# A change to a kernel

A Trainium2 kernel in raw Bass. Each change is traced through the code before it is run; then its result is given, and at the end why.

## The inputs

From the reference program:

~~~python
kernel_name = 'mk_seq_postln_d2_jaxref_r8_f2ff0c'
~~~

The reference program's inputs, by name, type and shape:

~~~text
L0_attn_x: float32 [2, 1024, 128]
L0_attn_Wq: float32 [128, 128]
L0_attn_bq: float32 [128]
L0_attn_Wk: float32 [128, 128]
L0_attn_bk: float32 [128]
L0_attn_Wv: float32 [128, 128]
L0_attn_bv: float32 [128]
L0_attn_Wo: float32 [128, 128]
L0_attn_bo: float32 [128]
L0_ffn_Wr: float32 [128, 8]
L0_ffn_br: float32 [8]
L0_ffn_W1: float32 [8, 128, 256]
L0_ffn_b1: float32 [8, 256]
L0_ffn_W2: float32 [8, 256, 128]
L0_ffn_b2: float32 [8, 128]
L1_attn_q_a: float32 [16, 128, 64]
L1_attn_q_b: float32 [16, 64, 8]
L1_attn_k_a: float32 [16, 128, 64]
L1_attn_k_b: float32 [16, 64, 8]
L1_attn_v_w: float32 [128, 128]
L1_attn_v_b: float32 [128]
L1_attn_o_w: float32 [128, 128]
L1_attn_o_b: float32 [128]
L1_ffn_q_w: float32 [128, 128]
L1_ffn_q_b: float32 [128]
L1_ffn_k_w: float32 [128, 64]
L1_ffn_k_b: float32 [64]
L1_ffn_v_w: float32 [128, 64]
L1_ffn_v_b: float32 [64]
L1_ffn_o_w: float32 [128, 128]
L1_ffn_o_b: float32 [128]
L1_ffn_router_w: float32 [128, 8]
L1_ffn_router_b: float32 [8]
L1_ffn_w1: float32 [8, 128, 256]
L1_ffn_b1: float32 [8, 256]
L1_ffn_w2: float32 [8, 256, 128]
L1_ffn_b2: float32 [8, 128]
~~~

## The kernel

This version passes the check below. Parts that the changes do not touch are left out, as marked.

~~~python
from contextlib import ExitStack
import concourse.bass as bass
from concourse import mybir
ALU = mybir.AluOpType
ACT = mybir.ActivationFunctionType
AX = mybir.AxisListType
F32 = mybir.dt.float32
BF16 = mybir.dt.bfloat16
U32 = mybir.dt.uint32
I32 = mybir.dt.int32
P = 128
B, S, D = 2, 1024, 128
T = B * S
NT = T // P
TB = S // P
H = 16
NH = B * H
E = 8
F = 2 * D
FB = F // P
CH = 512
# ... lines 22 to 29 stand in the diff
AHEAD = 2
FOURS = [range(h, h + 4) for h in range(0, H, 4)]
# ... lines 32 to 75 left out
ATTENTIONS = [Attention(0, 8, 8, True), Attention(1, 8, 8, True), Attention(2, 4, 4, False)]
# ... lines 77 to 102 left out
HEADS = [Head(g) for g in range(3 * NH)]
RUNS = (range(0, NH), range(NH, 3 * NH))
CHUNKS = [sum(hd.a.chunks for hd in HEADS[:g]) for g in range(3 * NH + 1)]
BATCHES = [sum(len(hd.a.batches) for hd in HEADS[:g]) for g in range(3 * NH + 1)]
GROUP = [sum(hd.ends_group for hd in HEADS[:g]) for g in range(3 * NH + 1)]
GROUPS = [[hd for hd in HEADS if GROUP[hd.g] == i] for i in range(GROUP[-1])]
# ... lines 109 to 124 left out
    return g, i - CHUNKS[g]
def at_head(g, k):
# ... lines 127 to 136 stand in the diff
def put(place, *steps):
    BETWEEN[place].extend(steps)
def put_attention_out(L, b, place, at=range(10)):
    c0, c1 = BY_SEQUENCE[b]
    k = 2 * L + 1
    at = [later(place, i) for i in at]
    put(at[0], ("aT", L, c0))
    put(at[1], ("aT", L, c1))
    if L == 2:
        put(at[2], ("mla", L, c0))
        put(at[3], ("mla", L, c1))
        return at[4]
    put(at[2], ("proj", L, c0))
    put(at[3], ("proj", L, c1), ("stats", k, c0))
    put(at[4], ("stats", k, c1))
    put(at[5], ("root", k, (c0, c1)))
    put(at[6], ("norm", k, c0), ("norm", k, c1))
# ... lines 154 to 164 stand in the diff
        return later(place, every * n)
    put(at(0), ("qk", i))
# ... lines 167 to 174 left out
def put_stores(L, b, g, at_once, first=0):
# ... lines 176 to 181 left out
def put_norm(k, chunks, place, every=1):
    for c in chunks:
        put(place, ("stats", k, c))
    put(later(place, every), ("root", k, tuple(chunks)))
    for c in chunks:
        put(later(place, 2 * every), ("norm", k, c))
    return later(place, 3 * every)
put_stores(0, 1, put_stores(0, 0, 0, [], first=2), [])
for c, g in enumerate((4, 6, 8, 10)):
    put(at_head(g, 1), ("bias", 0, c))
# ... lines 192 to 209 stand in the diff
put_stores(1, 1, 38, [2, 1])
place = put_attention_out(1, 0, at_head(49, 1))
put_qkv(2, 0, place)
place = put_qkv(2, 1, later(place, 3))
put_stores(2, 0, later(place, 1)[1] + 1, [2, 1])
place = put_attention_out(1, 1, at_head(65, 1), (0, 2, 4, 6, 8, 10, 12, 15, 17, 19))
# ... lines 216 to 229 stand in the diff
ROOT_OF = {(step[1], c): i + 1 for i, step in enumerate(ROOTS) for c in step[2]}
NORM_OF = {step[1:]: i + 1 for i, step in enumerate(NORMS)}
# ... lines 232 to 238 left out
def build(nc, inp, out):
    ctx = ExitStack()
    with ctx:
        def sb(name, shape, dt=F32):
            return ctx.enter_context(nc.sbuf_tensor(name, shape, dt))
        sems = {}
        def sem(name):
            if name not in sems:
                sems[name] = ctx.enter_context(nc.semaphore(name))
# ... lines 248 to 253 stand in the diff
        acc = sb("acc", [P, NT, D])
        parts = [sb("q_parts", [P, PARTS, T], BF16), sb("k_parts", [P, PARTS, T], BF16)]
        rest = sb("rest", [P, 4, CH])
        qk = sb("qk", [P, RING, 2, S], BF16)
        v_all = [sb("v8", [P, NH, TB, 9]), sb("v4", [P, NH, TB, 5])]
        v_heads = [sb("v_head8", [P, RING, TB, Q]), sb("v_head4", [P, RING, TB, Q])]
        probs = sb("probs", [P, 9, CH])
        sums = sb("sums", [P, 2, CH])
# ... lines 262 to 271 left out
        aT = sb("aT", [P, T])
        hidden = probs[:, 0:4, :].rearrange("p (m f) c -> p m f c", f=FB)
# ... lines 274 to 277 left out
        logits = sb("logits", [P, NT, E])
        top = sb("top", [P, NT, E])
        top_at = sb("top_at", [P, NT, E], U32)
        top_f = sb("top_f", [P, NT, 2])
        small = sb("small", [P, 6, NT])
# ... lines 283 to 288 stand in the diff
        ident16 = sb("ident16", [P, P], BF16)
        mask16 = sb("mask16", [P, 4, P], BF16)
        w_sb = {n: sb("sb_" + n, list(ap.shape)) for n, (ap, _) in inp.items()
# ... lines 292 to 296 left out
        bank = [ctx.enter_context(nc.psum_tensor(f"bank{i}", [P, CH], F32)) for i in range(8)]
# ... lines 298 to 300 left out
        Y = [bank[5], bank[6]]
        SHARED = bank[7]
# ... lines 303 to 318 left out
        def loaded(eng, g):
            eng.wait_ge(sem(f"loaded_{g}"), 16 * sum(len(pieces(n)) for n in groups[g]))
        def ge(eng, name, value):
            if value > 0:
                eng.wait_ge(sem(name), value)
        def taken(eng, *step):
# ... lines 325 to 330 stand in the diff
            if a.layer == 1:
# ... lines 332 to 336 left out
        def tokens(c):
            return slice(CH * c, CH * (c + 1))
        def tiles(c):
            return slice(TPC * c, TPC * (c + 1))
        def of_sequence(b):
            return slice(TB * b, TB * (b + 1))
# ... lines 343 to 345 left out
        def bcast(ap):
            return ap.unsqueeze(2).to_broadcast([P, TB, E])
# ... lines 348 to 350 left out
        def _(sp):
# ... lines 352 to 389 left out
            def between(place):
                for kind, *which in BETWEEN[place]:
                    if kind == "store":
                        store_part(*which)
            def head(run, g):
# ... lines 395 to 397 left out
                if g + 1 < run.stop:
# ... lines 399 to 404 stand in the diff
                if c == 0:
                    for piece in load("attn0"):
                        load_weight(*piece)
            sp.wait_ge(sem("constants"), CONSTANTS)
            for row in (QUERY_ROWS, P // 2 + QUERY_ROWS):
                sp.dma_start(qk[row:row + PARTS, :, 1, :], qk[96:96 + PARTS, :, 1, :]).then_inc(sem("ones"), 16)
            sp.wait_ge(sem("ones"), 32)
# ... lines 412 to 416 left out
                store_part(0, 0, 1, p)
            load_max(0)
# ... lines 419 to 428 stand in the diff
            for g in RUNS[1][0:AHEAD + 1]:
# ... lines 430 to 432 left out
            for g in RUNS[1]:
                head(RUNS[1], g)
# ... lines 435 to 440 stand in the diff
                             ).then_inc(sem("stored"), 16)
            sp.wait_ge(sem("stored"), 16 * NCH)
        @block.gpsimd
        def _(pool):
            made = [0]
            linked = [0]
            def link(ins):
                linked[0] += 1
                ins.then_inc(sem("gpsimd_chain"), 1)
                pool.wait_ge(sem("gpsimd_chain"), linked[0])
            def constant(ins):
                made[0] += 1
                ins.then_inc(sem("constants"), 1)
# ... lines 454 to 460 left out
            constant(nc.gpsimd.affine_select(out=ident16[:], in_=ident16[:], compare_op=ALU.not_equal, fill=1.0, base=0,
                                             pattern=[[-1, P]], channel_multiplier=1))
            constant(nc.gpsimd.affine_select(out=mask16[:], in_=mask16[:], compare_op=ALU.is_ge, fill=LOWEST, base=0,
                                             pattern=[[0, 4], [-1, P]], channel_multiplier=1))
# ... lines 465 to 467 left out
            for v in v_all:
                constant(nc.gpsimd.memset(v[:, :, :, 0:1], 1.0))
# ... lines 470 to 479 stand in the diff
                wd = ATTENTIONS[L].width
# ... lines 481 to 483 left out
            def between(place):
                for kind, *which in BETWEEN[place]:
                    if kind == "bias":
                        L, c = which
                        if L == 0:
                            loaded(pool, "attn0")
                            pool.wait_ge(sem(f"loaded_x{c}"), 16)
                        else:
                            loaded(pool, "attn1")
                            pool.wait_ge(sem("normed"), NORM_OF[(2, c)])
                        nc.gpsimd.tensor_tensor(x_plus[:, tiles(c), :], x[:, tiles(c), :],
                                                w_sb[f"bo{L}"][:].unsqueeze(1).to_broadcast([P, TPC, D]), ALU.add
                                                ).then_inc(sem("biased"), 1)
                    if kind == "third":
                        L, c, w = item_of(which[0])
                        third(which[0], L, w, tokens(c))
                    if kind == "root":
                        k, chunks = which
                        group = slice(TPC * chunks[0], TPC * (chunks[-1] + 1))
                        pool.wait_ge(sem("var"), STATS_OF[(k, chunks[-1])])
                        link(nc.gpsimd.tensor_scalar(rstd[:, group], mean_var[:, group, 1], LN_EPS, None, ALU.add))
                        nc.gpsimd.tensor_tensor(rstd[:, group], rstd[:, group], minus_half[:, group], ALU.pow
# ... lines 506 to 517 stand in the diff
                ge(pool, "pv", BATCHES[max(g - RING + 1, 0)])
                if a.layer == 0 and hd.n == 0:
                    pool.wait_ge(sem("v_first"), NCH)
# ... lines 521 to 558 left out
                pool.wait_ge(sem("probs"), CHUNKS[g] + c + 1)
# ... lines 560 to 579 left out
            for f, run in enumerate(RUNS):
                for g in run[0:AHEAD]:
                    take_v(g)
                for g in run[0:AHEAD]:
                    split_max(g)
# ... lines 585 to 593 stand in the diff
                for c in chunks:
                    act.wait_ge(sem("xT_ps"), c + 1)
                    nc.scalar.activation(xT[:, tokens(c)], bank[c % 2][:], ACT.Copy).then_inc(sem("xT_first"), 1)
            def second(i, L, w, t):
# ... lines 598 to 602 left out
                nc.scalar.activation(parts[w][0:wd, 1, t], rest[0:wd, i % 4, :], ACT.Copy).then_inc(sem("part2"), 1)
# ... lines 604 to 619 left out
            def between(place):
                for step in BETWEEN[place]:
                    kind, *which = step
                    if kind == "aT":
                        L, c = which
                        full(act, step)
                        nc.scalar.activation(aT[0:ATTENTIONS[L].width, tokens(c)], SHARED[0:ATTENTIONS[L].width, :],
                                             ACT.Copy).then_inc(sem("taken"), 1)
                    if kind == "mla":
                        full(act, step)
                        nc.scalar.activation(xT[:, tokens(which[1])], SHARED[:], ACT.Identity,
                                             bias=w_sb["bo2"][:, 0:1]).then_inc(sem("taken"), 1)
# ... lines 632 to 637 stand in the diff
                        full(act, step)
                        nc.scalar.activation(w_eff[w][:, columns], SHARED[:, columns], ACT.Copy
                                             ).then_inc(sem("taken"), 1)
                    if kind == "gateT":
                        full(act, step)
                        nc.scalar.activation(gateT[:, tokens(which[1])], SHARED[0:E, :], ACT.Copy
                                             ).then_inc(sem("taken"), 1)
# ... lines 645 to 648 left out
                                             ).then_inc(sem("taken"), 1)
# ... lines 650 to 666 left out
                        nc.scalar.activation(into, into, ACT.Exp).then_inc(sem("route_exp"), 1)
# ... lines 668 to 672 left out
                act.wait_ge(sem("pv"), BATCHES[GROUPS[i][-1].g + 1])
                ge(act, "out", i - 1)
                nc.scalar.activation(sums[:, i % 2, :], SUM[:], ACT.Copy).then_inc(sem("sums"), 1)
            def take_out(i):
                a = GROUPS[i][0].a
                act.wait_ge(sem("out"), i + 1)
                ge(act, "total", ADDS[max(i - 1, 0)])
                nc.scalar.activation(by_quarter[:, i % 2, :, :, 0:a.group * a.dv],
                                     SHARED[:].rearrange("p (t g c) -> p t g c", t=4, g=4)[:, :, :, 0:a.group * a.dv],
                                     ACT.Copy).then_inc(sem("by_quarter"), 1)
# ... lines 683 to 691 left out
                                             scale=hd.a.scale).then_inc(sem("probs"), 1)
# ... lines 693 to 701 left out
            def experts(f, last):
                def hid(m):
                    at = UNITS * f + m
                    act.wait_ge(sem("hid_ps"), at + 1)
# ... lines 706 to 720 stand in the diff
                    between(at_unit(f, m, 0))
                    between(at_unit(f, m, 1))
            act.wait_ge(sem("identity"), 2)
            nc.scalar.activation(sums[:, 0, 0:1], ident[:, 0:1], ACT.Copy).then_inc(sem("table"), 1)
# ... lines 725 to 733 left out
        def _(dve):
            linked = [0]
            def link(ins):
                linked[0] += 1
                ins.then_inc(sem("vector_chain"), 1)
                dve.wait_ge(sem("vector_chain"), linked[0])
            def v_out(a, c, ps):
                bv = qkv_weights(a)[3]
                for t in range(TPC):
                    tile = TPC * c + t
                    ins = nc.vector.tensor_tensor(
# ... lines 745 to 788 left out
            def normalise(i):
                first = GROUPS[i][0]
                a, G, h = first.a, first.a.group, first.h
                o = total[:, i % 2, :, 0:G * a.dv].rearrange("p t (g d) -> p t g d", g=G)
                dve.wait_ge(sem("total"), ADDS[i + 1])
                nc.vector.reciprocal(den_inv[:, i % 2, :, 0:G], o[:, :, :, 0]).then_inc(sem("normalised"), 1)
                dve.wait_ge(sem("normalised"), 2 * i + 1)
                nc.vector.tensor_tensor(
                    a_tok[:, of_sequence(first.b), a.hd * h:a.hd * (h + G)].rearrange("p t (g d) -> p t g d", g=G),
                    o[:, :, :, 1:a.dv], den_inv[:, i % 2, :, 0:G].unsqueeze(3).to_broadcast([P, TB, G, a.hd]),
                    ALU.mult).then_inc(sem("normalised"), 1)
# ... lines 800 to 814 left out
                return found
# ... lines 816 to 822 stand in the diff
                    link(nc.vector.tensor_tensor(x_plus[:, t, :], x[:, t, :], acc[:, t, :], ALU.add))
# ... lines 824 to 851 left out
                                        ).then_inc(sem("taken"), 1)
# ... lines 853 to 864 left out
            def picked(s):
                link(nc.vector.tensor_copy(top_f[:, s, :], top_at[:, s, 0:2]))
                for i in range(2):
                    ins = nc.vector.tensor_tensor(pick[:, i, s], iota[:].unsqueeze(1).to_broadcast([P, TB, E]),
                                                  bcast(top_f[:, s, i]), ALU.is_equal)
                link(ins)
            def route_weights(f, b):
                s = of_sequence(b)
                w1, w2, tmp, inv = (small[:, i, s] for i in (1, 2, 3, 4))
                dve.wait_ge(sem("route_exp"), B * f + b + 1)
                if f == 0:
# ... lines 876 to 882 stand in the diff
                    link(nc.vector.tensor_tensor(logits[:, s, :], logits[:, s, :], bcast(inv), ALU.mult))
                    top_two(b)
                    picked(s)
                    link(nc.vector.tensor_tensor(tmp, top[:, s, 0], top[:, s, 1], ALU.add))
# ... lines 887 to 893 stand in the diff
                    if kind == "proj":
# ... lines 895 to 898 left out
                        nc.vector.tensor_tensor(x_plus[:, t, :], SHARED[:].rearrange("p (t d) -> p t d", d=D),
                                                x_plus[:, t, :], ALU.add).then_inc(sem("taken"), 1)
# ... lines 901 to 914 left out
                    if kind == "route_top":
# ... lines 916 to 921 stand in the diff
                        full(dve, step)
                        v_out(ATTENTIONS[L], c, SHARED).then_inc(sem("taken"), 1)
            def rests(place):
                for kind, *which in BETWEEN[place]:
                    if kind == "qk":
# ... lines 927 to 949 stand in the diff
            qkv_first()
            dve.wait_ge(sem("constants"), CONSTANTS)
# ... lines 952 to 960 left out
        def _(pe):
            mm = nc.tensor.matmul
            tenant = ["", 0]
            def move_in(name, value):
                ge(pe, *tenant)
                tenant[:] = [name, value]
# ... lines 967 to 1043 left out
                pe.wait_ge(sem("probs"), CHUNKS[g] + a.batches[k][-1] + 1)
# ... lines 1045 to 1055 left out
                ins.then_inc(sem("pv"), 1)
            def turn_sums(i):
                pe.wait_ge(sem("sums"), i + 1)
                move_in("by_quarter", i + 1)
                for t in range(4):
                    ins = nc.tensor.transpose(SHARED[:, P * t:P * (t + 1)], sums[:, i % 2, P * t:P * (t + 1)], ident[:])
                ins.then_inc(sem("out"), 1)
            def between(place):
                for step in BETWEEN[place]:
# ... lines 1065 to 1108 left out
                        pe.wait_ge(sem("gate"), B * f + c // CB + 1)
# ... lines 1110 to 1126 left out
                        ins = mm(SHARED[0:a.width, :], qkv_weights(a)[w], xT[:, tokens(c)], start=True, stop=True)
                    if kind == "v":
# ... lines 1129 to 1134 stand in the diff
                        loaded(pe, "low_rank")
                        move_in("taken", TAKEN[step])
# ... lines 1137 to 1140 left out
            def head(run, g, asked):
                hd = HEADS[g]
                for k, batch in enumerate(hd.a.batches):
# ... lines 1144 to 1157 left out
                    between(at_head(g, k))
# ... lines 1159 to 1184 stand in the diff
                    between(at_unit(f, m, 0))
# ... lines 1186 to 1189 left out
            pe.wait_ge(sem("constants"), CONSTANTS)
            for f, run in enumerate(RUNS):
# ... lines 1192 to 1201 left out
                    asked = head(run, g, asked)
# ... lines 1203 to 1209 stand in the diff
    from concourse import mybir as _mybir
# ... lines 1211 to 1214 left out
    arrays, inp = {}, {}
# ... lines 1216 to 1218 left out
        inp[name] = (nc.dram_tensor("in_" + name, a.shape, _mybir.dt.from_np(a.dtype), kind="ExternalInput").ap(), group)
# ... lines 1220 to 1261 left out
~~~

## The check

Each version is built for the chip and then run in the instruction-level simulator with its race detector on. The run must end, and the outputs must be finite and agree with the reference within bounds. A version can fail by a data race, a semaphore race, a deadlock, NaN or inf, wrong values, a read of memory that it has not written, or a refusal by the build. The simulator fills memory that was never written with NaN and refuses most reads of bytes that still belong to an earlier tile.

## Change 1, to the kernel above

~~~diff
--- before.py
+++ after.py
@@ -22,8 +22,12 @@
 NCH = T // CH
 TPC = CH // P
 CB = NCH // B
-UNITS = NCH * E
 BY_SEQUENCE = ((0, 1), (2, 3))
+TOP = 2
+BLOCKS = (TOP * S + E * (P - 1)) // P
+BLOCK_UNITS = -(-BLOCKS // TPC)
+UNITS = BLOCK_UNITS + CB * E
+IN_FRONT = 6
 PARTS = 3
 RING = 4
 QUERY_ROWS = 61
@@ -127,10 +131,20 @@
     return (0, g, k) if g < NH else (2, g, k)
 def at_unit(f, m, half):
     return (1 + 2 * f, m, half)
+def units_places(f):
+    return ([at_unit(f, -1, i) for i in range(IN_FRONT)]
+            + [at_unit(f, m, half) for m in range(UNITS) for half in range(2)])
+def blocks_of(m):
+    return range(TPC * m, min(TPC * (m + 1), BLOCKS))
+def blocks_in(f, m):
+    mine = [len(blocks_of(i)) for i in range(m % 2, BLOCK_UNITS, 2)]
+    return f * sum(mine) + sum(mine[:m // 2 + 1])
+def dense_unit(m):
+    return CB + (m - BLOCK_UNITS) // E, (m - BLOCK_UNITS) % E
 PLACES = ([at_head(g, k) for g in RUNS[0] for k in range(2)]
-          + [at_unit(0, m, half) for m in range(UNITS) for half in range(2)]
+          + units_places(0)
           + [at_head(g, k) for g in RUNS[1] for k in range(len(HEADS[g].a.batches))]
-          + [at_unit(1, m, half) for m in range(UNITS) for half in range(2)])
+          + units_places(1))
 BETWEEN = {place: [] for place in PLACES}
 def later(place, by):
     return PLACES[PLACES.index(place) + by]
@@ -154,11 +168,17 @@
     put(at[7], ("xT", k, c0))
     put(at[8], ("xT", k, c1))
     return at[9]
-def put_routing(f, b, place, at=range(9)):
-    c0, c1 = BY_SEQUENCE[b]
-    for i, step in zip(at, (("logits", f, b), ("route_top", f, b), ("route_exp", f, b), ("route_weights", f, b),
-                            ("route_gate", f, b), ("gateT", f, c0), ("gateT", f, c1), ("gb", f, c0), ("gb", f, c1))):
+def put_routing(f, b, place, at):
+    for i, step in zip(at, ("logits", "route_top", "route_exp", "route_weights", "route_gate")):
+        put(later(place, i), (step, f, b))
+def put_gate_sums(f, b, place, at=range(4)):
+    for i, step in zip(at, [(kind, f, c) for c in BY_SEQUENCE[b] for kind in ("gateT", "gb")]):
         put(later(place, i), step)
+def put_places_of_tokens(f, place, at, each):
+    for i, step in zip(at, ("ranks", "blocks", "slots", "biases")):
+        put(later(place, i), (step, f))
+    for i in range(TOP * TB):
+        put(later(place, at[2] + 1 + i // each), ("scatter", f, i))
 def put_qkv(L, c, place, every=1):
     i = item(L, c, 0)
     def at(n):
@@ -192,18 +212,26 @@
 for w in range(2):
     for quarter in range(4):
         put(at_head(13 + 2 * w + quarter // 2, quarter % 2), ("eff", w, quarter))
-put_routing(0, 0, put_attention_out(0, 0, at_head(17, 1), (0, 1, 2, 4, 5, 7, 8, 10, 11, 12)),
-            (0, 1, 3, 4, 5, 7, 8, 9, 10))
-put_routing(0, 1, put_attention_out(0, 1, at_unit(0, 2, 0)))
+place = put_attention_out(0, 0, at_head(17, 1), (0, 1, 2, 4, 5, 7, 8, 10, 11, 12))
+put_routing(0, 0, place, (0, 1, 3, 4, 5))
+put_places_of_tokens(0, place, (6, 7, 8, 9), 2)
 def put_next_qkv(c, place):
     place = put_norm(2, (c,), place)
     put(place, ("xT", 2, c))
     return put_qkv(1, c, later(place, 1))
-put_next_qkv(0, at_unit(0, 12, 0))
-put_next_qkv(1, at_unit(0, 16, 0))
-put(at_unit(0, 19, 0), ("bias", 1, 0))
-put(at_unit(0, 19, 1), ("bias", 1, 1))
-put_next_qkv(2, at_unit(0, 25, 0))
+first = at_unit(0, -1, 0)
+put_attention_out(0, 1, first, (0, 1, 2, 3, 4, 5, 6, 7, 9, 10))
+for m, i in enumerate((4, 5, 6, 8, 10, 12)):
+    put(later(first, i), ("gx", 0, m))
+put_routing(0, 1, first, (11, 12, 13, 14, 15))
+put_gate_sums(0, 1, first, (16, 17, 19, 20))
+put_gate_sums(0, 0, first, (13, 14, 15, 18))
+for c, i in enumerate((26, 31)):
+    put(later(first, 19), ("gather", 0, c))
+    put(later(first, i), ("combine", 0, c))
+    put_next_qkv(c, later(first, i + 1))
+    put(later(first, i + 8), ("bias", 1, c))
+put_next_qkv(2, later(first, 40))
 put_next_qkv(3, at_head(32, 0))
 put(at_head(36, 1), ("bias", 1, 2))
 put(at_head(37, 1), ("bias", 1, 3))
@@ -216,14 +244,27 @@
 put_qkv(2, 2, place, 2)
 place = put_qkv(2, 3, later(place, 6), 2)
 put_stores(2, 1, later(place, 1)[1] + 1, [2, 1])
-put_routing(1, 0, put_attention_out(2, 0, at_head(82, 0), (0, 2, 4, 6, 8)), (0, 2, 4, 6, 10, 13, 15, 17, 19))
-put_routing(1, 1, put_attention_out(2, 1, at_unit(1, 2, 0)), (0, 1, 2, 3, 6, 8, 9, 10, 11))
-put_norm(4, (0,), at_unit(1, 13, 0))
-put_norm(4, (1,), at_unit(1, 16, 0))
-put_norm(4, (2,), at_unit(1, 25, 0))
+place = put_attention_out(2, 0, at_head(82, 0), (0, 2, 4, 6, 8))
+put_routing(1, 0, place, (0, 2, 4, 6, 10))
+put(later(place, 1), ("mtok", 0))
+put(later(place, 3), ("mtok", 1))
+put_places_of_tokens(1, place, (12, 14, 16, 20), 1)
+first = at_unit(1, -1, 0)
+for m, i in enumerate((0, 1, 6, 8, 10, 12)):
+    put(later(first, i), ("gx", 1, m))
+put_attention_out(2, 1, first, (2, 3, 4, 5, 6))
+put_routing(1, 1, first, (7, 8, 9, 11, 13))
+put_gate_sums(1, 1, first, (14, 15, 16, 17))
+put_gate_sums(1, 0, first, (18, 19, 20, 21))
+for c, i in enumerate((26, 31)):
+    put(later(first, 19), ("gather", 1, c))
+    put(later(first, i), ("combine", 1, c))
+    put_norm(4, (c,), later(first, i + 1))
+put_norm(4, (2,), later(first, 38))
 put(PLACES[-1], ("stats", 4, 3), ("root", 4, (3,)), ("norm", 4, 3))
 THROUGH_BANK = [step for place in PLACES for step in BETWEEN[place]
-                if step[0] in ("aT", "proj", "mla", "xT", "logits", "gateT", "gb", "qk", "v", "eff")]
+                if step[0] in ("aT", "proj", "mla", "xT", "logits", "gateT", "gb", "qk", "v", "eff", "ranks", "mtok",
+                               "gx")]
 TAKEN = {step: i + 1 for i, step in enumerate(THROUGH_BANK)}
 ROOTS = [step for place in PLACES for step in BETWEEN[place] if step[0] == "root"]
 NORMS = [step for place in PLACES for step in BETWEEN[place] if step[0] == "norm"]
@@ -248,6 +289,8 @@
             return sems[name]
         qk_dram = [nc.dram_tensor(f"qk_parts_{a.layer}", (B, 2, a.width, PARTS * PARTS, S), BF16, kind="Internal").ap()
                    for a in ATTENTIONS]
+        x_blocks = [nc.dram_tensor(f"x_blocks_{f}", (BLOCKS * P, D), F32, kind="Internal").ap() for f in range(2)]
+        y_blocks = [nc.dram_tensor(f"y_blocks_{f}", (BLOCKS * P, D), F32, kind="Internal").ap() for f in range(2)]
         x = sb("x", [P, NT, D])
         xT = sb("xT", [P, T])
         x_plus = sb("x_plus", [P, NT, D])
@@ -283,6 +326,26 @@
         pick = sb("pick", [P, 2, NT, E])
         gate = sb("gate", [P, NT, E])
         gateT = aT[0:E, :]
+        zeros = sb("zeros", [P, D])
+        weighted = sb("weighted", [P, TOP, TB, E])
+        chosen = sb("chosen", [P, TB + 1, E], BF16)
+        ranks = sb("ranks", [P, TB + 1, E])
+        counted = sb("counted", [P, 5, E])
+        tables = sb("tables", [P, BLOCKS, E])
+        block_at_i = sb("block_at_i", [P, BLOCKS], I32)
+        block_at = sb("block_at", [P, BLOCKS])
+        expert = sb("expert", [P, BLOCKS])
+        expert_i = sb("expert_i", [P, BLOCKS], I32)
+        b1_blocks = sb("b1_blocks", [P, FB, BLOCKS])
+        places_f = sb("places_f", [P, TOP, TB])
+        places = sb("places", [P, TOP * TB], U32)
+        earlier16 = sb("earlier16", [P, P], BF16)
+        ones16 = sb("ones16", [P, P], BF16)
+        before128 = sb("before128", [P, E, E])
+        xg = [parts[0][:, i, S:T].bitcast(F32) for i in range(2)]
+        xgT = [parts[1][:, i, S:T].bitcast(F32) for i in range(2)]
+        y_out = sums
+        yg = probs[:, 4:8, :].rearrange("p a (t d) -> p (a t) d", d=D)
         iota_i = sb("iota_i", [P, E], I32)
         iota = sb("iota", [P, E])
         ident = sb("ident", [P, P])
@@ -325,6 +388,8 @@
             eng.wait_ge(sem("taken"), TAKEN[step])
         def full(eng, step):
             eng.wait_ge(sem("shared_full"), TAKEN[step])
+        def block_weights(f):
+            return w_sb[f"w1_{1 - f}"], w_sb[f"w2_{1 - f}"]
         def qkv_weights(a):
             if a.layer == 0:
                 return w_sb["wqT0"][:], w_sb["wkT0"][:], w_sb["wvT0"][:], w_sb["bv0"], w_sb["bq0"], w_sb["bk0"]
@@ -399,6 +464,47 @@
                     load_max(g + 1)
                 for k in range(len(hd.a.batches)):
                     between(at_head(g, k))
+            def load_w1(f, m):
+                for j in blocks_of(m):
+                    e = nc.sync.value_load(expert_i[0:1, j:j + 1], min_val=0, max_val=E - 1)
+                    sp.dma_start(block_weights(f)[0][:, TPC * (m % 2) + j % TPC, :],
+                                 inp[f"w1_{f}"][0][:, bass.ds(e, 1), :].rearrange("p a f -> p (a f)")
+                                 ).then_inc(sem(f"w1_in{m % 2}"), 16)
+            def load_w2(f, m):
+                for j in blocks_of(m):
+                    e = nc.sync.value_load(expert_i[0:1, j:j + 1], min_val=0, max_val=E - 1)
+                    sp.dma_start(block_weights(f)[1][:, TPC * (m % 2) + j % TPC, :, :].rearrange("p f d -> p (f d)"),
+                                 inp[f"w2_{f}"][0][:, bass.ds(e, 1), :, :].rearrange("p a f d -> p (a f d)")
+                                 ).then_inc(sem(f"w2_in{m % 2}"), 16)
+            def load_x(f, m):
+                n = len(blocks_of(m))
+                sp.dma_start(xg[m % 2][:, 0:P * n].rearrange("p (j d) -> p j d", d=D),
+                             x_blocks[f].rearrange("(j p) d -> p j d", p=P)[:, TPC * m:TPC * m + n, :]
+                             ).then_inc(sem(f"x_in{m % 2}"), 16)
+            def first_blocks(f):
+                sp.wait_ge(sem("experts_known"), f + 1)
+                ge(sp, "y_ps", UNITS * f)
+                for m in range(2):
+                    load_w1(f, m)
+                for m in range(2):
+                    load_w2(f, m)
+                sp.wait_ge(sem("scattered"), 16 * TOP * TB * (f + 1))
+                for m in range(2):
+                    load_x(f, m)
+            def blocks(f):
+                for m in range(BLOCK_UNITS):
+                    n = len(blocks_of(m))
+                    if m + 2 < BLOCK_UNITS:
+                        taken(sp, "gx", f, m)
+                        load_x(f, m + 2)
+                        sp.wait_ge(sem("hid_ps"), UNITS * f + m + 1)
+                        load_w1(f, m + 2)
+                        sp.wait_ge(sem("y_ps"), UNITS * f + m + 1)
+                        load_w2(f, m + 2)
+                    sp.wait_ge(sem("y_taken"), UNITS * f + m + 1)
+                    sp.dma_start(y_blocks[f].rearrange("(j p) d -> p j d", p=P)[:, TPC * m:TPC * m + n, :],
+                                 y_out[:, m % 2, 0:P * n].rearrange("p (j d) -> p j d", d=D)
+                                 ).then_inc(sem(f"y_stored{m % 2}"), 16)
             for c in range(NCH):
                 sp.dma_start(x[:, tiles(c), :], inp["x"][0].rearrange("(t p) d -> p t d", p=P)[:, tiles(c), :]
                              ).then_inc(sem(f"loaded_x{c}"), 16)
@@ -419,10 +525,15 @@
             first_weights = load("low_rank") + load("route0") + load("ffn0") + load("attn1")
             for g in RUNS[0]:
                 head(RUNS[0], g)
+                if g in (2, 4):
+                    sp.dma_start(x_blocks[g // 2 - 1].rearrange("(j p) d -> p j d", p=P),
+                                 zeros[:].unsqueeze(1).to_broadcast([P, BLOCKS, D])).then_inc(sem("cleared"), 16)
                 if 0 < g <= len(first_weights):
                     load_weight(*first_weights[g - 1])
             for piece in first_weights[RUNS[0].stop - 1:]:
                 load_weight(*piece)
+            first_blocks(0)
+            blocks(0)
             for four in range(len(FOURS)):
                 for p in range(PARTS):
                     store_part(1, 0, four, p)
@@ -435,6 +546,8 @@
                 at = g - RUNS[1].start - 6
                 if 0 <= at < len(later_weights):
                     load_weight(*later_weights[at])
+            first_blocks(1)
+            blocks(1)
             for c in range(NCH):
                 sp.wait_ge(sem("normed"), NORM_OF[(4, c)])
                 sp.dma_start(out.rearrange("(t p) d -> p t d", p=P)[:, tiles(c), :], x[:, tiles(c), :]
@@ -470,10 +583,21 @@
             for v in v_heads:
                 constant(nc.gpsimd.memset(v[:], 0.0))
             constant(nc.gpsimd.iota(iota_i[:], pattern=[[1, E]], base=0, channel_multiplier=0))
+            constant(nc.gpsimd.iota(block_at_i[:], pattern=[[P, BLOCKS]], base=0, channel_multiplier=0))
+            constant(nc.gpsimd.memset(chosen[:], 0.0))
+            constant(nc.gpsimd.memset(zeros[:], 0.0))
+            constant(nc.gpsimd.memset(earlier16[:], 1.0))
+            constant(nc.gpsimd.memset(ones16[:], 1.0))
+            constant(nc.gpsimd.memset(before128[:], float(P)))
             pool.wait_ge(sem("constants"), made[0])
             constant(nc.gpsimd.memset(qk[96:96 + PARTS, :, 1, :], 1.0))
             pool.wait_ge(sem("constants"), made[0])
             constant(nc.gpsimd.tensor_copy(iota[:], iota_i[:]))
+            constant(nc.gpsimd.tensor_copy(block_at[:], block_at_i[:]))
+            constant(nc.gpsimd.affine_select(out=earlier16[:], in_=earlier16[:], compare_op=ALU.is_ge, fill=0.0, base=-1,
+                                             pattern=[[1, P]], channel_multiplier=-1))
+            constant(nc.gpsimd.affine_select(out=before128[:], in_=before128[:], compare_op=ALU.is_ge, fill=0.0, base=-1,
+                                             pattern=[[1, E], [-1, E]], channel_multiplier=0))
             pool.wait_ge(sem("constants"), made[0])
             assert made[0] == CONSTANTS
             def third(i, L, w, t):
@@ -506,12 +630,35 @@
                                                 ).then_inc(sem("rstd"), 1)
                     if kind == "route_gate":
                         route_gate(*which)
+                    if kind == "scatter":
+                        scatter(*which)
+                    if kind == "gather":
+                        gather(*which)
             def route_gate(f, b):
                 s = of_sequence(b)
                 pool.wait_ge(sem("route_weights"), B * f + b + 1)
                 for i in range(2):
-                    link(nc.gpsimd.tensor_tensor(pick[:, i, s], pick[:, i, s], bcast(small[:, 1 + i, s]), ALU.mult))
-                nc.gpsimd.tensor_tensor(gate[:, s], pick[:, 0, s], pick[:, 1, s], ALU.add).then_inc(sem("gate"), 1)
+                    link(nc.gpsimd.tensor_tensor(weighted[:, i], pick[:, i, s], bcast(small[:, 1 + i, s]), ALU.mult))
+                nc.gpsimd.tensor_tensor(gate[:, s], weighted[:, 0], weighted[:, 1], ALU.add).then_inc(sem("gate"), 1)
+            def scatter(f, i):
+                t = i % TB
+                pool.wait_ge(sem("slots"), f + 1)
+                pool.wait_ge(sem("cleared"), 32)
+                if f == 1:
+                    taken(pool, "mtok", t // TPC)
+                tokens_of = (x, x_plus)[f]
+                nc.gpsimd.indirect_dma_start(x_blocks[f], bass.IndirectOffsetOnAxis(ap=places[:, i:i + 1], axis=0),
+                                             tokens_of[:, t, :], None).then_inc(sem("scattered"), 16)
+            def gather(f, c):
+                pool.wait_ge(sem("pv"), BATCHES[RUNS[f].stop])
+                for m in range(2):
+                    pool.wait_ge(sem(f"y_stored{m}"), 16 * BLOCK_UNITS // 2 * (f + 1))
+                for i in (0, 1):
+                    for t in range(TPC * c, TPC * (c + 1)):
+                        at = TB * i + t
+                        nc.gpsimd.indirect_dma_start(
+                            yg[:, at, :], None, y_blocks[f],
+                            bass.IndirectOffsetOnAxis(ap=places[:, at:at + 1], axis=0)).then_inc(sem(f"gathered{c}"), 16)
             def take_v(g):
                 hd = HEADS[g]
                 a = hd.a
@@ -585,9 +732,9 @@
                 for g in run:
                     head(run, g)
                 add_quarters(GROUP[run.stop - 1])
-                for m in range(UNITS):
-                    for half in range(2):
-                        between(at_unit(f, m, half))
+                between(later(at_unit(f, -1, 0), -1))
+                for place in units_places(f):
+                    between(place)
         @block.scalar
         def _(act):
             def transposed_first(chunks):
@@ -632,6 +779,11 @@
                     if kind == "xT":
                         full(act, step)
                         nc.scalar.activation(xT[:, tokens(which[1])], SHARED[:], ACT.Copy).then_inc(sem("taken"), 1)
+                    if kind == "mtok":
+                        full(act, step)
+                        nc.scalar.activation(x_plus[:, tiles(which[0]), :],
+                                             SHARED[:].rearrange("p (t d) -> p t d", d=D), ACT.Copy
+                                             ).then_inc(sem("taken"), 1)
                     if kind == "eff":
                         w, quarter = which
                         columns = slice(D // 4 * quarter, D // 4 * (quarter + 1))
@@ -706,15 +858,24 @@
                     if m >= 2:
                         act.wait_ge(sem("y_ps"), at - 1)
                     for fb in range(FB):
-                        e = m % E
-                        nc.scalar.activation(hidden[:, m % 2, fb, :], bank[2 * (m % 2) + fb][:],
-                                             ACT.Relu if f == 0 else ACT.Gelu,
-                                             bias=w_sb[f"b1_{f}"][:, FB * e + fb:FB * e + fb + 1]
-                                             ).then_inc(sem("hid"), 1)
+                        into, ps = hidden[:, m % 2, fb, :], bank[2 * (m % 2) + fb]
+                        if m < BLOCK_UNITS:
+                            act.wait_ge(sem("b1_blocks"), f + 1)
+                            for j in blocks_of(m):
+                                of = slice(P * (j % TPC), P * (j % TPC + 1))
+                                ins = nc.scalar.activation(into[:, of], ps[:, of], ACT.Relu if f == 0 else ACT.Gelu,
+                                                           bias=b1_blocks[:, fb, j:j + 1])
+                        else:
+                            e = dense_unit(m)[1]
+                            ins = nc.scalar.activation(into, ps[:], ACT.Relu if f == 0 else ACT.Gelu,
+                                                       bias=w_sb[f"b1_{f}"][:, FB * e + fb:FB * e + fb + 1])
+                        ins.then_inc(sem("hid"), 1)
                 loaded(act, f"ffn{f}")
                 take_sums(last)
+                take_out(last)
+                for i in range(IN_FRONT):
+                    between(at_unit(f, -1, i))
                 hid(0)
-                take_out(last)
                 for m in range(UNITS):
                     if m + 1 < UNITS:
                         hid(m + 1)
@@ -816,7 +977,10 @@
             def layer_sum(k, c):
                 t = tiles(c)
                 f = k // 2 - 1
-                dve.wait_ge(sem("y_taken"), UNITS * f + E * (c + 1))
+                if c < CB:
+                    dve.wait_ge(sem("combined"), CB * f + c + 1)
+                else:
+                    dve.wait_ge(sem("y_taken"), UNITS * f + BLOCK_UNITS + E * (c - CB + 1))
                 xt = x[:, t, :].rearrange("p t d -> p (t d)")
                 xp = x_plus[:, t, :].rearrange("p t d -> p (t d)")
                 if f == 0:
@@ -876,7 +1040,7 @@
                     picked(s)
                     link(nc.vector.tensor_scalar(tmp, small[:, 0, s], 1.0, None, ALU.add))
                     link(nc.vector.reciprocal(w1, tmp))
-                    nc.vector.tensor_tensor(w2, small[:, 0, s], w1, ALU.mult).then_inc(sem("route_weights"), 1)
+                    link(nc.vector.tensor_tensor(w2, small[:, 0, s], w1, ALU.mult))
                 else:
                     link(nc.vector.reduce_sum(tmp, logits[:, s, :], AX.X))
                     link(nc.vector.reciprocal(inv, tmp))
@@ -887,7 +1051,60 @@
                     link(nc.vector.tensor_scalar(tmp, tmp, 1e-8, None, ALU.add))
                     link(nc.vector.reciprocal(inv, tmp))
                     link(nc.vector.tensor_tensor(w1, top[:, s, 0], inv, ALU.mult))
-                    nc.vector.tensor_tensor(w2, top[:, s, 1], inv, ALU.mult).then_inc(sem("route_weights"), 1)
+                    link(nc.vector.tensor_tensor(w2, top[:, s, 1], inv, ALU.mult))
+                if b == 0:
+                    nc.vector.tensor_tensor(chosen[:, 0:TB, :], pick[:, 0, s], pick[:, 1, s], ALU.add
+                                            ).then_inc(sem("route_weights"), 1)
+                else:
+                    nc.vector.engine_nop().then_inc(sem("route_weights"), 1)
+            def take_ranks(step):
+                full(dve, step)
+                nc.vector.tensor_copy(ranks[:], SHARED[:, 0:(TB + 1) * E].rearrange("p (t e) -> p t e", e=E)
+                                      ).then_inc(sem("taken"), 1)
+                taken(dve, *step)
+            def block_of(f):
+                many, start, end = (counted[:, i, :] for i in range(3))
+                per_expert = tables[:, 0:E, :]
+                link(nc.vector.tensor_tensor(per_expert, ranks[:, TB, :].unsqueeze(2).to_broadcast([P, E, E]),
+                                             block_at[:, 0:E].unsqueeze(1).to_broadcast([P, E, E]), ALU.is_gt))
+                link(nc.vector.reduce_sum(many, per_expert, AX.X))
+                link(nc.vector.tensor_tensor(per_expert, before128[:], many.unsqueeze(1).to_broadcast([P, E, E]),
+                                             ALU.mult))
+                link(nc.vector.reduce_sum(start, per_expert, AX.X))
+                link(nc.vector.scalar_tensor_tensor(end, many, float(P), start, ALU.mult, ALU.add))
+                link(nc.vector.tensor_tensor(tables[:], block_at[:].unsqueeze(2).to_broadcast([P, BLOCKS, E]),
+                                             end.unsqueeze(1).to_broadcast([P, BLOCKS, E]), ALU.is_ge))
+                link(nc.vector.reduce_sum(expert[:], tables[:], AX.X))
+                link(nc.vector.tensor_scalar(expert[:], expert[:], float(E - 1), None, ALU.min))
+                nc.vector.tensor_copy(expert_i[:], expert[:]).then_inc(sem("experts_known"), 1)
+            def slots(f):
+                s = of_sequence(0)
+                link(nc.vector.tensor_tensor(ranks[:, 0:TB, :], ranks[:, 0:TB, :],
+                                             counted[:, 1, :].unsqueeze(1).to_broadcast([P, TB, E]), ALU.add))
+                for i in range(TOP):
+                    link(nc.vector.tensor_tensor(tables[:, 0:TB, :], pick[:, i, s], ranks[:, 0:TB, :], ALU.mult))
+                    link(nc.vector.reduce_sum(places_f[:, i, :], tables[:, 0:TB, :], AX.X))
+                nc.vector.tensor_copy(places[:], places_f[:].rearrange("p i t -> p (i t)")).then_inc(sem("slots"), 1)
+            def biases(f):
+                loaded(dve, f"ffn{f}")
+                of_expert = w_sb[f"b1_{f}"][:].rearrange("p (e f) -> p f e", f=FB)
+                for fb in range(FB):
+                    link(nc.vector.tensor_tensor(tables[:], expert[:].unsqueeze(2).to_broadcast([P, BLOCKS, E]),
+                                                 iota[:].unsqueeze(1).to_broadcast([P, BLOCKS, E]), ALU.is_equal))
+                    link(nc.vector.tensor_tensor(tables[:], tables[:],
+                                                 of_expert[:, fb, :].unsqueeze(1).to_broadcast([P, BLOCKS, E]), ALU.mult))
+                    link(nc.vector.reduce_sum(b1_blocks[:, fb, :], tables[:], AX.X))
+                nc.vector.engine_nop().then_inc(sem("b1_blocks"), 1)
+            def combine(f, c):
+                dve.wait_ge(sem(f"gathered{c}"), 16 * TOP * TPC * (f + 1))
+                taken(dve, "gb", f, c)
+                for i in range(TOP):
+                    for t in range(TPC * c, TPC * (c + 1)):
+                        ins = nc.vector.scalar_tensor_tensor(acc[:, t, :], yg[:, TB * i + t, :], small[:, 1 + i, t:t + 1],
+                                                             acc[:, t, :], ALU.mult, ALU.add)
+                    if i == 0:
+                        link(ins)
+                ins.then_inc(sem("combined"), 1)
             def between(place):
                 for step in BETWEEN[place]:
                     kind, *which = step
@@ -916,6 +1133,23 @@
                         route_top(*which)
                     if kind == "route_weights":
                         route_weights(*which)
+                    if kind == "ranks":
+                        take_ranks(step)
+                    if kind == "blocks":
+                        block_of(*which)
+                    if kind == "slots":
+                        slots(*which)
+                    if kind == "biases":
+                        biases(*which)
+                    if kind == "combine":
+                        combine(*which)
+                    if kind == "gx":
+                        f, m = which
+                        n = P * len(blocks_of(m))
+                        full(dve, step)
+                        if m >= 2:
+                            dve.wait_ge(sem("hid_ps"), UNITS * f + m - 1)
+                        nc.vector.tensor_copy(xgT[m % 2][:, 0:n], SHARED[:, 0:n]).then_inc(sem("taken"), 1)
                     if kind == "v":
                         L, c = which
                         loaded(dve, f"attn{L}")
@@ -927,23 +1161,31 @@
                         L, c, w = item_of(which[0])
                         second_rest(which[0], L, w, tokens(c), SHARED).then_inc(sem("taken"), 1)
             def experts(f, last):
+                normalise(last)
+                for i in range(IN_FRONT):
+                    between(at_unit(f, -1, i))
+                dve.wait_ge(sem("out"), last + 1)
                 for m in range(UNITS):
-                    c, e = m // E, m % E
                     at = UNITS * f + m
                     between(at_unit(f, m, 0))
                     rests(at_unit(f, m, 0))
                     dve.wait_ge(sem("y_ps"), at + 1)
-                    if e == 0:
-                        taken(dve, "gb", f, c)
-                    ge(dve, "y_taken", at)
-                    for t in range(TPC):
-                        tile = TPC * c + t
-                        ins = nc.vector.scalar_tensor_tensor(acc[:, tile, :], Y[m % 2][:, P * t:P * (t + 1)],
-                                                             gate[:, tile, e:e + 1], acc[:, tile, :],
-                                                             ALU.mult, ALU.add)
+                    ps = Y[m % 2]
+                    if m < BLOCK_UNITS:
+                        n = P * len(blocks_of(m))
+                        ge(dve, f"y_stored{m % 2}", 16 * (BLOCK_UNITS // 2 * f + m // 2))
+                        ins = nc.vector.tensor_copy(y_out[:, m % 2, 0:n], ps[:, 0:n])
+                    else:
+                        c, e = dense_unit(m)
+                        if e == 0:
+                            taken(dve, "gb", f, c)
+                        ge(dve, "y_taken", at)
+                        for t in range(TPC):
+                            tile = TPC * c + t
+                            ins = nc.vector.scalar_tensor_tensor(acc[:, tile, :], ps[:, P * t:P * (t + 1)],
+                                                                 gate[:, tile, e:e + 1], acc[:, tile, :],
+                                                                 ALU.mult, ALU.add)
                     ins.then_inc(sem("y_taken"), 1)
-                    if m == 0:
-                        normalise(last)
                     between(at_unit(f, m, 1))
                     rests(at_unit(f, m, 1))
             loaded(dve, "attn0")
@@ -1129,6 +1371,28 @@
                         L, c = which
                         move_in("taken", TAKEN[step])
                         ins = values(ATTENTIONS[L], c, SHARED)
+                    if kind == "ranks":
+                        pe.wait_ge(sem("route_weights"), B * which[0] + 1)
+                        move_in("taken", TAKEN[step])
+                        ins = mm(SHARED[:, 0:(TB + 1) * E], earlier16[:], chosen[:].rearrange("p t e -> p (t e)"),
+                                 start=True, stop=False, skip_group_check=True)
+                        for t in range(TB):
+                            ins = mm(SHARED[:, E * (t + 1):E * (TB + 1)].rearrange("p (t e) -> p t e", e=E), ones16[:],
+                                     chosen[:, t:t + 1, :].to_broadcast([P, TB - t, E]), start=False, stop=t == TB - 1,
+                                     skip_group_check=True)
+                    if kind == "mtok":
+                        taken(pe, "mla", 2, which[0])
+                        move_in("taken", TAKEN[step])
+                        for t in range(TPC):
+                            tile = TPC * which[0] + t
+                            ins = nc.tensor.transpose(SHARED[:, P * t:P * (t + 1)], xT[:, P * tile:P * (tile + 1)], ident[:])
+                    if kind == "gx":
+                        f, m = which
+                        pe.wait_ge(sem(f"x_in{m % 2}"), 16 * (BLOCK_UNITS // 2 * f + m // 2 + 1))
+                        move_in("taken", TAKEN[step])
+                        for j in blocks_of(m):
+                            at = P * (j % TPC)
+                            ins = nc.tensor.transpose(SHARED[:, at:at + P], xg[m % 2][:, at:at + P], ident[:])
                     if kind == "eff":
                         w, quarter = which
                         a_n, b_n = (("q_aT", "q_b"), ("k_aT", "k_b"))[w]
@@ -1159,26 +1423,46 @@
                 return asked
             def experts(f, last):
                 def up(m):
-                    c, e = m // E, m % E
                     ge(pe, "hid", FB * (UNITS * f + m - 1))
-                    for fb in range(FB):
-                        ins = mm(bank[2 * (m % 2) + fb][:], w_sb[f"w1_{f}"][:, e, P * fb:P * (fb + 1)],
-                                 xT[:, tokens(c)], start=True, stop=True)
+                    if m < BLOCK_UNITS:
+                        taken(pe, "gx", f, m)
+                        pe.wait_ge(sem(f"w1_in{m % 2}"), 16 * blocks_in(f, m))
+                        w1 = block_weights(f)[0]
+                        for fb in range(FB):
+                            for j in blocks_of(m):
+                                of = slice(P * (j % TPC), P * (j % TPC + 1))
+                                ins = mm(bank[2 * (m % 2) + fb][:, of],
+                                         w1[:, TPC * (m % 2) + j % TPC, P * fb:P * (fb + 1)], xgT[m % 2][:, of],
+                                         start=True, stop=True)
+                    else:
+                        c, e = dense_unit(m)
+                        if e == 0:
+                            taken(pe, *(("xT", 1, c) if f == 0 else ("mla", 2, c)))
+                        for fb in range(FB):
+                            ins = mm(bank[2 * (m % 2) + fb][:], w_sb[f"w1_{f}"][:, e, P * fb:P * (fb + 1)],
+                                     xT[:, tokens(c)], start=True, stop=True)
                     ins.then_inc(sem("hid_ps"), 1)
                 def down(m):
-                    e = m % E
                     at = UNITS * f + m
                     ge(pe, "y_taken", at - 1)
                     pe.wait_ge(sem("hid"), FB * (at + 1))
-                    for t in range(TPC):
+                    if m < BLOCK_UNITS:
+                        pe.wait_ge(sem(f"w2_in{m % 2}"), 16 * blocks_in(f, m))
+                    for t in range(TPC if m >= BLOCK_UNITS else len(blocks_of(m))):
                         for fb in range(FB):
-                            ins = mm(Y[m % 2][:, P * t:P * (t + 1)], hidden[:, m % 2, fb, P * t:P * (t + 1)],
-                                     w_sb[f"w2_{f}"][:, e, fb, :], start=fb == 0, stop=fb == FB - 1)
+                            if m < BLOCK_UNITS:
+                                w2 = block_weights(f)[1][:, TPC * (m % 2) + t, fb, :]
+                            else:
+                                w2 = w_sb[f"w2_{f}"][:, dense_unit(m)[1], fb, :]
+                            ins = mm(Y[m % 2][:, P * t:P * (t + 1)], hidden[:, m % 2, fb, P * t:P * (t + 1)], w2,
+                                     start=fb == 0, stop=fb == FB - 1)
                     ins.then_inc(sem("y_ps"), 1)
                 loaded(pe, f"ffn{f}")
                 pe.wait_ge(sem("max_taken"), CHUNKS[RUNS[f].stop])
+                turn_sums(last)
+                for i in range(IN_FRONT):
+                    between(at_unit(f, -1, i))
                 up(0)
-                turn_sums(last)
                 for m in range(UNITS):
                     if m + 1 < UNITS:
                         up(m + 1)
@@ -1203,7 +1487,7 @@
                 last = run.stop - 1
                 probs_by_v(last, len(HEADS[last].a.batches) - 1)
                 experts(f, GROUP[last])
-CONSTANTS = 14
+CONSTANTS = 23
 def kernel(**inputs):
     import numpy as np
     import concourse.bacc as bacc
~~~

### Trace

1. Hunks in order.
- Constants: `BLOCKS` = (2048 + 1016)//128 = 23, `BLOCK_UNITS` = 6, `UNITS` = 6 + 2*8 = 22, `IN_FRONT` = 6.
- Places: 6 + 44 = 50 for each expert phase. New steps: ranks, blocks, slots, biases, scatter, gather, combine, gx, mtok.
- Buffers: `x_blocks`/`y_blocks` in DRAM, small SBUF tables, and the aliases `xg`, `xgT` (parts, S:T), `y_out` (sums), `yg` (probs 4..7).
- SP: expert-indexed weight loads, row loads and stores, clears.
- Pool: nine constants, `weighted`, scatter, gather.
- ACT: mtok, biases per block, earlier `take_out`.
- DVE: routing tables, gx copies, combine, block evacuation.
- PE: ranks, mtok and gx matmuls, block up/down, earlier `turn_sums`.
- `CONSTANTS` 14 to 23.

2. Constants. Added are one iota, five memsets, one `tensor_copy` and two `affine_select`: 9, and 14 + 9 = 23. Each in-place select follows `pool.wait_ge(sem("constants"), made[0])`. `earlier16` keeps i > p, an exclusive prefix. `before128` keeps e > e'. Closed.

3. Ranks. The first matmul covers 72 columns with start. Trip t=0 adds to columns 8:72 with rhs [P,8,8]; t=7 adds to 64:72 with [P,1,8]. All columns were written by the first, so under the Trainium skill's PSUM page (has_written) the later ones add. Tile 8 of `chosen` is zero from the memset, so it ends as the total. 0/1 values in bf16 are exact and the sum is fp32.

4. Tables. `many` counts 128j < count for j=0..7, the ceiling up to 8 blocks. `start` uses `before128`, `end` is start + 128*many. `expert` counts ends <= 128j and is clamped to 7, legal for `value_load`. At most 23 blocks arise, so places stay below 2944. Each dependent DVE step goes through `link`. `pick` must stay 0/1 for `slots`, and `route_gate` now writes `weighted` instead of `pick`. Closed.

5. Does a padded row bring NaN? `zeros` is broadcast into both `x_blocks` at g=2 and g=4, and scatter waits `cleared` 32, the total of both DMAs. SP loads rows only after `scattered` 256*(f+1), 16 scatters each. The rows of the 16 scatters are distinct, since each (token, choice) has its own rank within its expert. They are mutually unordered but touch disjoint rows; whether the checker reads the real indices is not visible.

6. Weight slots. f=0 uses the buffers of `w1_1`/`w2_1`, and their real load comes in RUNS[1], after SP has waited `y_taken` for unit 5. f=1 uses `w1_0`/`w2_0` after `y_ps` 22. Parity 0 has 12 blocks, parity 1 has 11. The wait for unit 0 is 64, unit 2 is 128, unit 5 is 176; f=1 unit 5 is 352. A next load of one parity is issued only after `hid_ps` or `y_ps` m+1, hence after the wait that counted the previous one. The DMA page's warning about two transfers sharing a semaphore is met: each wait is for everything in flight.

7. Aliases. `xg[i]` is 1024 bf16 = 512 fp32, four blocks. Layer 0's sequence-1 parts were stored for heads 16..31, which read them back. The next write to S:T is `put_next_qkv(2)` from first+40, and the last gx is at first+12. `y_out`: DVE waits `out` last+1, so PE's transposes of `sums` are done; unit 2 waits `y_stored0` 16, and f=1 unit 0 waits 48. `yg` lies in slots 4..7, `hidden` in 0..3, and gather waits `pv` of the whole run. Run 1 rewrites probs only after layer-1 qkv, which follows combine.

8. Deadlock in f=0? gx stands at first+4,5,6,8,10,12, and `up(m)` needs gx m. `up(2)` is at the start of trip 1, gx2 in unit 0 half 0. `up(5)` is in trip 4, gx5 in unit 3. PE's gx3 needs `load_x(3)`, issued after SP sees `y_taken` 1; DVE gives that in unit 0 after gx2 and `down(0)`. gx4 needs `y_taken` 2, given in unit 1 before PE's place (2,0). DVE's gx2 waits `hid_ps` 1, already produced by `up(0)`. No cycle.

9. The front. PE does `turn_sums(last)`, ACT `take_sums` then `take_out`, Pool `add_quarters`, DVE `normalise(last)`, all before the front places, so aT for sequence 1 finds its tokens. ACT runs `hid(0)` after the front, as PE runs `up(0)`.

10. Dense units. `dense_unit(6)` = (2, 0). `up(6)` is in trip 5 and waits xT(1,2), placed at first+7. DVE's unit 6 needs gb c2 at first+17 = unit 5 half 1: just before. Unit 14 needs gb c3 at first+20. In f=1 these stand at 15 and 17. `layer_sum` for c2 needs 14 units; first+40 is unit 17 half 0, and first+38 in f=1 is unit 16. c3 needs 22, met at the last place.

11. Gather and combine. Gather sits at first+19 behind `y_stored` 48 per parity, three stores each. Pool has done `route_gate` (15 or 13) by then, so nobody needs Pool for units 0..5. Combine for c waits 128*(f+1) of `gathered{c}`, eight DMAs, at 26 and 31; gb c0 and c1 lie at 14, 18 (f=0) and 19, 21 (f=1). `link(ins)` parts the two additions into `acc`.

12. f=0 placement: attention out ends at place 47, ranks 53, biases 56, scatters 56..63, the last head place. Pool gets an added `between(later(at_unit(f,-1,0),-1))`. Does Pool's head already run that place? Its calls are left out; no verdict rests on it.

13. f=1 placement: the last scatter is 40 places after `at_head(82, 0)`. With three batches per layer-2 head there are 42 places; with two there would be 28, and the last scatter would come after gx0's place. The batch list is left out. The separate `len(HEADS[g].a.batches)` for RUNS[1] suggests that layer 2 has more than two.

14. mtok writes `x_plus` from the transposed xT at +1 and +3 after mla was taken. `x_plus` is otherwise dead until `layer_sum`, and Pool waits `taken` for mtok before each scatter. For f=0 the scatter reads normed `x`, ordered through logits; `x` is overwritten only after combine.

15. Space: the new tables add about 3.9 KB. The base total cannot be formed, so it is left open.

16. Weighing. The riskiest new accesses are the unordered scatters into `x_blocks`, closed by distinct places and the wait for `scattered` 256*(f+1), and the gx/load ring, closed by step 8. What stays open is unseen: Pool's lagging places, layer 2's batch count, how the checker treats indirect writes, and the base total of the space. No printed line closes into a fault, so the forecast is a pass.

Verdict before the run: it passes the check (chance of passing: 69 in 100).

### Result

The version passed the check. It also gave the right result on a Trainium2 chip.

## Why change 1 passed

A near version produced NaN or inf:

~~~text
NonfiniteError: x_blocks_0 has 5760 nan elements, 8.7890625%
~~~

From that version to this one:

~~~diff
--- before.py
+++ after.py
@@ -327,4 +327,5 @@
         gate = sb("gate", [P, NT, E])
         gateT = aT[0:E, :]
+        zeros = sb("zeros", [P, D])
         weighted = sb("weighted", [P, TOP, TB, E])
         chosen = sb("chosen", [P, TB + 1, E], BF16)
@@ -525,4 +526,7 @@
             for g in RUNS[0]:
                 head(RUNS[0], g)
+                if g in (2, 4):
+                    sp.dma_start(x_blocks[g // 2 - 1].rearrange("(j p) d -> p j d", p=P),
+                                 zeros[:].unsqueeze(1).to_broadcast([P, BLOCKS, D])).then_inc(sem("cleared"), 16)
                 if 0 < g <= len(first_weights):
                     load_weight(*first_weights[g - 1])
@@ -582,4 +586,5 @@
             constant(nc.gpsimd.iota(block_at_i[:], pattern=[[P, BLOCKS]], base=0, channel_multiplier=0))
             constant(nc.gpsimd.memset(chosen[:], 0.0))
+            constant(nc.gpsimd.memset(zeros[:], 0.0))
             constant(nc.gpsimd.memset(earlier16[:], 1.0))
             constant(nc.gpsimd.memset(ones16[:], 1.0))
@@ -639,4 +644,5 @@
                 t = i % TB
                 pool.wait_ge(sem("slots"), f + 1)
+                pool.wait_ge(sem("cleared"), 32)
                 if f == 1:
                     taken(pool, "mtok", t // TPC)
@@ -1482,5 +1488,5 @@
                 probs_by_v(last, len(HEADS[last].a.batches) - 1)
                 experts(f, GROUP[last])
-CONSTANTS = 22
+CONSTANTS = 23
 def kernel(**inputs):
     import numpy as np
~~~

The place most easily broken is the padding. Each expert's rows round up to whole blocks of 128, so `x_blocks` has 23 * 128 = 2944 rows while the 16 scatters write 2048. `load_x` reads every row.

The near version lacks the `zeros` DMAs and reports `x_blocks_0 has 5760 nan elements, 8.7890625%`. That share makes the checked access 65536 elements, or 512 rows of 128: the size of one four-block `load_x`. 5760 / 128 = 45 rows no scatter had reached. The message names the tensor, not the instruction, so `load_x` is likely.

Here SP fills both tensors at `if g in (2, 4)`. Pool's `pool.wait_ge(sem("cleared"), 32)` holds every scatter until both fills have landed, so zeros cannot overwrite a token. SP loads only after `scattered` reaches 256 * (f + 1). The `memset` of `zeros` precedes SP's wait on `CONSTANTS`, 23 with it.

The deciding rule, that never-written memory is filled with NaN and that a float32 load such as `load_x` may not read it, comes from the stated check and the message. The near version on a chip: not run.

The trace in hindsight. The forecast was right. Step 5 decided it: it asks about NaN in padded rows and closes on the `zeros` fills, `cleared` 32 and `scattered` 256*(f+1). Step 16 nevertheless ranks the unordered scatters and the gx/load ring as the riskiest accesses, not the padding.

Step 15 is false in "the new tables add about 3.9 KB": the sixteen new tiles sum to 3800 bytes per partition.

Steps 12 and 13 rested on left-out lines, Pool's calls inside its head and the layer-2 batch list. Step 13's "suggests that layer 2 has more than two" is a guess. Step 5 left open how the checker treats indirect writes. The pass shows that none of these is a fault under the check, and that the space suffices; it does not show the batch count or how the checker treats indirect writes; the right result on the chip adds that this version works there.

To carry over. When rows are scattered into a padded DRAM buffer that is later read in whole blocks, check that the padding is written before the first read and that the scatters wait for that fill's full count.
